# A change to a kernel

A Trainium2 kernel in Tile. Each change is traced through the code before it is run; then its result is given, and at the end why.

## The inputs

From the reference program:

~~~python
kernel_name = 'mk_gnn_resnorm_d1_gnn_r8_718a2d'
~~~

The reference program's inputs, by name, type and shape:

~~~text
x: float32 [6250, 64]
src: int32 [206250]
dst: int32 [206250]
edge_attr_64: float32 [206250, 64]
L0_gnn_Wq: float32 [3, 64, 64]
L0_gnn_bq: float32 [3, 64]
L0_gnn_Wk: float32 [3, 64, 64]
L0_gnn_bk: float32 [3, 64]
L0_gnn_Wv: float32 [3, 64, 64]
L0_gnn_bv: float32 [3, 64]
L0_gnn_We: float32 [3, 64, 64]
L0_gnn_Ws: float32 [3, 64, 64]
L0_gnn_bs: float32 [3, 64]
L0_gnn_ln_gamma: float32 [2, 64]
L0_gnn_ln_beta: float32 [2, 64]
~~~

## The kernel

This version passes the check below. Parts that the changes do not touch are left out, as marked.

~~~python
from contextlib import ExitStack
import concourse.bass as bass
import concourse.tile as tile
from concourse import mybir
from concourse.bass import ds
from concourse.masks import make_identity
from concourse._compat import with_exitstack
F32 = mybir.dt.float32
I32 = mybir.dt.int32
BF16 = mybir.dt.bfloat16
FP16 = mybir.dt.float16
F32R = mybir.dt.float32r
# ... lines 13 to 20 left out
CH = T * P
# ... lines 22 to 25 left out
W = 32
BITS = 5
FAR = 2.0**100
GS = 4
LB = 4
TC = 6
CE = TC * P
HT = TC // 2
HE = HT * P
FB = 4
KB = 4
WB = 8
NW = 8
# ... lines 39 to 41 left out
CELLS = 2 * NW - 1
HALF = NW // 2
GC = 16
ROWS = 8
PICKS = ((8,), (12, 14), (12, 14))
# ... lines 47 to 68 left out
):
    nc = tc.nc
    N = out.shape[0]
    NB = x.shape[0] // P
    NC = dst.shape[0]
    GS = 4
    groups = [(g, min(GS, NB - g)) for g in range(0, NB, GS)]
    J = -(-NC * NB // P)
    const = ctx.enter_context(tc.tile_pool(name="const", bufs=1))
# ... lines 78 to 86 left out
    for i, (w, b) in enumerate(((Wv, bv), (Wk, bk), (Ws, bs))):
        cols = slice(i * D, (i + 1) * D)
        nc.sync.dma_start(wcat[:, :, cols], w.rearrange("l i o -> i l o"))
        nc.scalar.dma_start(bcat[:, :, cols], b.partition_broadcast(P))
# ... lines 91 to 121 left out
    with tc.tile_pool(name="plan", bufs=1) as plan:
        NK = -(-NC // P)
        rows = plan.tile([P, NK, CH], I32, name="rows")
# ... lines 125 to 128 left out
        for k in range(NK):
            n = min(P, NC - k * P)
            nc.sync.dma_start(rows[:n, k, :], dst[k * P : k * P + n, :])
            nc.vector.tensor_reduce(first[:n, k : k + 1], rows[:n, k, :], AX.X, ALU.min)
            nc.vector.tensor_reduce(last[:n, k : k + 1], rows[:n, k, :], AX.X, ALU.max)
# ... lines 134 to 178 left out
        pair = plan.tile([P, J], F32, name="pair")
        nc.gpsimd.iota(pair, pattern=[[1, J]], base=0, channel_multiplier=J, allow_small_or_imprecise_dtypes=True)
# ... lines 181 to 183 left out
        nc.vector.tensor_scalar(of_c, pair, shift[:, 0:1], None, ALU.add)
        for b in range(NB - 1):
            past = plan.tile([P, J], F32, tag="past", bufs=2, name="past")
            nc.vector.tensor_scalar(past, pair, end[:, b : b + 1], None, ALU.is_ge)
# ... lines 188 to 197 left out
    total = nc.values_load(
# ... lines 199 to 201 left out
        skip_runtime_bounds_check_because="a sum of NB counts of at most NC each",
# ... lines 203 to 218 left out
    for layer in range(L):
        table = dram.tile([NB * P, 2 * D], F32, name=f"table{layer}")
        with tc.tile_pool(name=f"node{layer}", bufs=2) as work:
# ... lines 222 to 253 left out
        with tc.tile_pool(name=f"ahead{layer}", bufs=1) as ahead, tc.tile_pool(name=f"edge{layer}", bufs=2) as work:
# ... lines 255 to 276 left out
            def attend(pipe, iv, loaded):
                feat, to, _ = loaded
# ... lines 279 to 294 left out
                p_s = ps("s")
                nc.tensor.matmul(p_s, q, featT, start=True, stop=True)
# ... lines 297 to 299 left out
                nc.vector.tensor_tensor_reduce(
                    out=score,
                    in0=p_s,
# ... lines 303 to 333 left out
        with tc.tile_pool(name=f"post{layer}", bufs=2) as work:
# ... lines 335 to 364 left out
    with tc.tile_pool(name="end", bufs=1) as work:
# ... lines 366 to 403 left out
):
    nc = tc.nc
    N = out.shape[0]
    NB = x.shape[0] // P
    tiles = dst.shape[0] * T
# ... lines 409 to 412 left out
    NK = -(-NC // P)
# ... lines 414 to 419 left out
    for g, n in groups:
        f = min(1.0, (g + n) * P / N)
        slack = 1.0 + 6.0 * (NC * CE * f * (1.0 - f)) ** 0.5 / CE
        done.append(min(NC, int(-(-f * NC // 1) + slack)))
# ... lines 424 to 428 left out
    const = ctx.enter_context(tc.tile_pool(name="const", bufs=1))
# ... lines 430 to 433 left out
    feats = ctx.enter_context(tc.tile_pool(name="feats", bufs=FB))
    tos = ctx.enter_context(tc.tile_pool(name="tos", bufs=2))
    turns = ctx.enter_context(tc.tile_pool(name="turns", bufs=1))
    ahead = ctx.enter_context(tc.tile_pool(name="ahead", bufs=3))
    work = ctx.enter_context(tc.tile_pool(name="work", bufs=2))
    small = ctx.enter_context(tc.tile_pool(name="small", bufs=3))
    gates = ctx.enter_context(tc.tile_pool(name="gates", bufs=4 * LB))
    nodes = ctx.enter_context(tc.tile_pool(name="nodes", bufs=2))
    early = ctx.enter_context(ExitStack())
    sorts = early.enter_context(tc.tile_pool(name="sorts", bufs=2))
    stock = [early.enter_context(tc.tile_pool(name="picks0", bufs=2))]
# ... lines 445 to 451 left out
    def placed(layer, k):
        return k < NT and (layer > 0 or k >= U0)
    def picked(layer, k):
        if not placed(layer, k) or k < LEAD[layer]:
# ... lines 456 to 469 left out
    def fetch(layer, k):
        c0, m = batches[k]
        feat = feats.tile([P, LB * TC * 2 * D], F32, name="feat")
        if layer or placed(layer, k):
            half = feat[:, LB * TC * D :]
            if layer and placed(layer, k):
# ... lines 476 to 481 left out
        if not placed(layer, k):
# ... lines 483 to 491 left out
    def depth(n):
        return [(n // 2 + 1 - pair) // 2 for pair in range(LB // 2)]
# ... lines 494 to 516 left out
        pending.extend((layer, k, c) for c in range(batches[k][1]))
    def release(layer, upto, copy=nc.vector.tensor_copy):
        while pending and pending[0][0] == layer and pending[0][1] * LB + pending[0][2] < upto:
            layer, k, c = pending.pop(0)
# ... lines 521 to 537 left out
    rows = [start[:, k * CE : (k + 1) * CE].bitcast(I32) for k in range(NK)]
    nc.vector.memset(rows[NK - 1], N)
    for k in range(NK):
# ... lines 541 to 543 left out
        nc.sync.dma_start(rows[k][:whole, :], dst[e0 : e0 + whole * CE].rearrange("(c e) -> c e", e=CE))
        if whole < n:
            e0 += whole * CE
            nc.sync.dma_start(
                rows[k][whole:n, : REST * P], dst[e0 : e0 + REST * P].rearrange("(c e) -> c e", e=REST * P)
# ... lines 549 to 585 left out
    def locate(k, m):
        half = HE // 2
        for i in range(4):
            at = slice(k * CE + i * half, k * CE + (i + 1) * half)
            room = nodes.tile([P, 2, GS, P], F32, name="w", bufs=1).rearrange("p h j c -> p (h j c)")
            place = room[:, :half]
            bits = room[:, half : half + (BITS + 1) * half // 2].bitcast(BF16)
# ... lines 593 to 615 left out
        for at in (j * (BITS + 1), P + j * W):
# ... lines 617 to 628 left out
    for k in range(NK):
        n = min(P, NC - k * P)
        nc.vector.tensor_reduce(span[:n, k, 0:1], rows[k][:n, :], AX.X, ALU.min)
        nc.vector.tensor_reduce(span[:n, k, 1:2], rows[k][:n, :], AX.X, ALU.max)
# ... lines 633 to 638 left out
    def mask_out(k):
        n = min(P, NC - k * P)
        nc.vector.tensor_scalar(
            start[:n, k * CE : (k + 1) * CE], rows[k][:n], float(N), span[:n, k, 0:1], ALU.min, ALU.subtract
        )
    eq = const.tile([D, L, P], F32, name="eq")
    be = const.tile([P, L], F32, name="be")
    def widen(i):
# ... lines 647 to 649 left out
        room = nodes.tile([P, GS * P], F32, name="qs", bufs=1)
        e, wqT = room[:D, :P], room[:D, P : P + D]
# ... lines 652 to 668 left out
    def judge():
        for _ in range(3):
# ... lines 671 to 707 left out
    left = const.tile([1, CELLS, 2 * GC], BF16, name="left")
# ... lines 709 to 718 left out
    def tools():
# ... lines 720 to 735 left out
            bound[:, 2:CELLS:2], ruler[:, : NW - 1], float(STEP), float(WB * P), ALU.mult, ALU.add
        )
        nc.vector.memset(left[:, 0], 0.0)
        at = [ident[:, i::W] for i in range(ROW_K + 1)]
        nc.vector.scalar_tensor_tensor(keyc[:, 0], at[ROW_H], float(P), at[ROW_P], ALU.mult, ALU.add)
        whole = small.tile([P, LB], F32, name="whole", bufs=1)
        nc.vector.scalar_tensor_tensor(whole, at[ROW_H], float(KB), at[ROW_K], ALU.mult, ALU.add)
        nc.vector.scalar_tensor_tensor(pickc[:, 0], whole, float(P), at[ROW_P], ALU.mult, ALU.add)
        nc.vector.tensor_copy(pickc[:, 1], at[ROW_K])
        for row in (keyc, pickc[:, 1:]):
            for j in range(2):
                nc.vector.tensor_copy(row[:, 1, j::2], row[:, 0, 1 - j :: 2])
        for stamp in stamps:
            nc.vector.memset(stamp, 0.0)
            nc.vector.memset(stamp[:, :, ROW_ONE], 1.0)
    marks = {}
    def mark(g):
        c0 = g * GC
        m = min(GC, NT * LB - c0)
        n = m * TC
        H = 2 * m
        k, r0 = c0 // P, c0 % P
        S = src_b[:, c0 * TC : c0 * TC + n]
        misc = sorts.tile([P, ROWS, GC * TC], BF16, name="misc")[:, :, :n]
        pos = sorts.tile([P, GC * TC], F32, name="pos")[:, :n]
        room = sorts.tile([P, NW + 2, GC * TC], F32, name="spare", bufs=1)
        spare = room[:, :, :n]
        wide = room[:, :NW].rearrange("p r c -> p (r c)")
        past = wide.bitcast(BF16).rearrange("p (q i h) -> p q i h", q=2 * NW, i=HT)[:, :, :, :H]
        ranks = wide.bitcast(FP16).rearrange("p (i q h) -> p i q h", q=2 * NW, i=HT)[:, :, :, :H]
        kinds = sorts.tile([P, CELLS, HT, 2 * GC], BF16, name="kinds", bufs=1)[:, :, :, :H]
        flags = sorts.tile([P, 4, GC * TC], BF16, name="flags", bufs=1)
        adds = flags.rearrange("p r (i h) -> p r i h", i=HT)[:, :, :, :H]
        sofar = small.tile([1, NW, 2 * GC], F32, name="sofar", bufs=1)[:, :, :H]
        by = "p (h i) -> p h i"
        across = "p (h i) -> p i h"
        r, u, v = spare[:, NW], spare[:, NW + 1], spare[:, 0]
        nc.vector.tensor_tensor(
            past,
            S.rearrange(across, i=HT).unsqueeze(1).to_broadcast([P, CELLS + 1, HT, H]),
            bound.unsqueeze(2).unsqueeze(3).to_broadcast([P, CELLS + 1, HT, H]),
            ALU.is_ge,
        )
        yield
        nc.vector.tensor_tensor(kinds, past[:, :CELLS], past[:, 1:], ALU.subtract)
# ... lines 781 to 786 stand in the diff
        over = left[:, :, :H]
        yield
        for w in range(NW):
            nc.vector.scalar_tensor_tensor(
                sofar[:, w], total[:, 2 * w], -float(QUOTA), over[:, 2 * w], ALU.add, ALU.add
            )
            if w < NW - 1:
                nc.vector.scalar_tensor_tensor(
                    over[:, 2 * w + 2], sofar[:, w], 0.0, total[:, 2 * w + 1], ALU.min, ALU.add
                )
            if w % 3 == 2:
                yield
# ... lines 799 to 811 stand in the diff
        nc.vector.tensor_tensor(ranks[:, :, :4], ranks[:, :, :4], ranks[:, :, 4:NW], ALU.add)
        nc.vector.tensor_tensor(ranks[:, :, :2], ranks[:, :, :2], ranks[:, :, 2:4], ALU.add)
        nc.vector.tensor_tensor(r.rearrange(across, i=HT), ranks[:, :, 0], ranks[:, :, 1], ALU.add)
        yield
        el, back = [flags[:, i, :n] for i in range(2)]
        nc.vector.tensor_scalar(el, r, float(QUOTA), None, ALU.is_lt)
        nc.vector.tensor_scalar(back, r, 0.0, None, ALU.is_lt)
        nc.vector.scalar_tensor_tensor(r, u, float(QUOTA), r, ALU.mult, ALU.add)
        which, turned = spare[:, 2].bitcast(I32), spare[:, 3]
        nc.vector.scalar_tensor_tensor(which, back, -1.0, u, ALU.mult, ALU.add)
        nc.vector.tensor_scalar(which, which, 1, None, ALU.bitwise_and)
        nc.vector.tensor_scalar(turned, which, -2.0 * QUOTA, float(QUOTA), ALU.mult, ALU.add)
        nc.vector.tensor_tensor(turned, turned, odd[:, :n], ALU.mult)
        nc.vector.tensor_tensor(r, r, turned, ALU.add)
        yield
        pa = ps("a")
        taken = pa[:, :n].rearrange(by, i=HT)
        ends_up = el.rearrange(by, i=HT)
# ... lines 830 to 835 stand in the diff
        wide = spare[:, 1]
        nc.scalar.copy(wide, el)
        nc.vector.copy_predicated(pos, wide.bitcast(I32), r)
        yield
        whole = [spare[:, 2 + i].bitcast(I32) for i in range(2)]
        nc.vector.scalar_tensor_tensor(v, u, -float(STEP), S, ALU.mult, ALU.add)
        nc.vector.scalar_tensor_tensor(whole[1], back, float(STEP), v, ALU.mult, ALU.add)
        nc.scalar.copy(whole[0], S)
        nc.vector.copy_predicated(whole[0], wide.bitcast(I32), whole[1])
        nc.vector.tensor_scalar(whole[1], whole[0], P - 1, None, ALU.bitwise_and)
        nc.scalar.copy(misc[:, ROW_P - 1], whole[1])
        yield
        shift_by = P.bit_length() - 1
        other = [u.bitcast(I32), r.bitcast(I32)]
        nc.vector.tensor_scalar(other[0], whole[0], shift_by + KB.bit_length() - 1, None, ALU.logical_shift_right)
        nc.scalar.copy(misc[:, ROW_H - 1], other[0])
        nc.vector.tensor_scalar(other[1], whole[0], shift_by, KB - 1, ALU.logical_shift_right, ALU.bitwise_and)
        nc.scalar.copy(misc[:, ROW_K - 1], other[1])
        yield
        pn = ps("a")
        w0 = r0 // W * W
        wide = min(W, NC - k * P - w0)
        place = pn[:, : TC * wide].rearrange("p (t c) -> p c t", t=TC)[:, r0 - w0 : r0 - w0 + m]
        for t in range(TC):
            nc.tensor.transpose(
                pn[:, t * wide : (t + 1) * wide],
# ... lines 862 to 867 stand in the diff
            nc.vector.tensor_scalar(row, v, 2.0**b, None, ALU.is_ge)
            if b:
                nc.vector.scalar_tensor_tensor(v, row, -(2.0**b), v, ALU.mult, ALU.add)
            if b == 2:
                yield
        marks[g] = misc, pos
        yield
    moved = set()
    crossed = set()
    class Part:
        def __init__(self, move, h, i):
            self.move, self.h, self.i = move, h, i
        def load(self):
            h = self.h
            self.raw = sorts.tile([P, 2, HT * D], F32, name="raw", bufs=5)
            e0 = (self.move.c0 + 2 * self.i) * CE
            mine = ea[e0 : e0 + 2 * CE].rearrange("(c h t p) d -> h p c t d", c=2, h=2, p=P)[h]
            for c in range(2):
                nc.sync.dma_start(self.raw[:, c].rearrange("p (t d) -> p t d", d=D), mine[:, c])
        def prepare(self, stage):
            def upper(whole):
                return whole.bitcast(BF16)[:, :, 1::2]
            if stage == 0:
                self.rest = sorts.tile([P, 2, HT * D], F32, name="rest", bufs=2)
                nc.vector.tensor_tensor(self.rest, self.raw, upper(self.raw), ALU.subtract)
            elif stage == 1:
                end = sorts.tile([P, 2, HT * D], BF16, name="end", bufs=2)
                nc.vector.tensor_tensor(end, self.rest, upper(self.rest), ALU.subtract)
                self.thirds = upper(self.raw), upper(self.rest), end
    class Move:
        def __init__(self, k, n):
            self.k, self.c0 = k, k * LB
            self.eT = [None, None]
            self.stamp = stamps[n % 2]
            self.hits = {}
            self.parts = [Part(self, h, i) for h in range(2) for i in range(2)]
        def impress(self):
            misc, self.pos = marks[self.c0 // GC]
            self.at = (self.c0 % GC) * TC
            spots = slice(self.at, self.at + LB * TC)
            nc.vector.tensor_copy(self.stamp[:, :, :BITS], misc[:, :BITS, spots].rearrange("p r c -> p c r"))
            nc.vector.tensor_copy(
                self.stamp[:, :, ROW_P : ROW_K + 1], misc[:, BITS:, spots].rearrange("p r c -> p c r")
            )
        def row(self, h, i, t):
# ... lines 913 to 917 left out
        def products(self, h, i, t):
            if not t:
                self.px = ps("x")
                if i:
                    self.pm = ps("m")
            for part in range(3):
                for j in range(2):
                    nc.tensor.matmul(
                        self.px[j * D : (j + 1) * D, :HE],
                        self.parts[2 * h + i].thirds[part][:, j, t * D : (t + 1) * D],
                        self.hits[h, 2 * i + j, t],
                        start=(t == 0 and part == 0),
                        stop=(t == HT - 1 and part == 2),
                    )
            if i:
                for c in range(LB):
                    nc.tensor.matmul(
                        self.pm[c * W : (c + 1) * W, :HE],
                        self.stamp[:, c * TC + h * HT + t, :],
                        self.hits.pop((h, c, t)),
                        start=(t == 0),
                        stop=(t == HT - 1),
                    )
            if t == HT - 1:
                self.drain(h, i)
        def drain(self, h, i):
            def halves(t):
# ... lines 945 to 947 left out
            if i:
                if not h:
                    self.to = sorts.tile([P, CE], BF16, name="to", bufs=1)
                nc.scalar.copy(halves(self.to), spread(self.pm))
            if not h:
                self.eT[i] = sorts.tile([P, CE], F32, name="eT")
            nc.scalar.copy(halves(self.eT[i]), spread(self.px))
# ... lines 955 to 957 left out
        def across(self, i, h):
# ... lines 959 to 963 left out
            if placed(0, self.k):
# ... lines 965 to 971 left out
            if not placed(0, self.k):
# ... lines 973 to 978 left out
        def shade(self, h):
# ... lines 980 to 982 left out
            cols = slice(h * HE, (h + 1) * HE)
            nc.tensor.matmul(pm[:, :HE], codeW, self.to[:, cols], start=True, stop=True)
            nc.scalar.copy(self.mask[:, cols], pm[:, :HE])
# ... lines 986 to 1029 left out
    def sorter():
# ... lines 1031 to 1034 left out
        for move in moves:
            g = move.c0 // GC
            if g not in [a for a, _ in marked]:
                marked.append((g, move))
# ... lines 1039 to 1044 left out
        yield from mark(marked.pop(0)[0])
# ... lines 1046 to 1050 left out
        opened.append(True)
        yield
        marking = iter(())
        for n, move in enumerate(moves):
            if marked and (n + 2 >= len(moves) or moves[n + 2] is marked[0][1]):
                marking = mark(marked.pop(0)[0])
            for s in range(n * 4 * HT, (n + 1) * 4 * HT):
                part, t = steps[s]
                if part is move.parts[3] and not t and n + 1 < len(moves):
                    for _ in marking if moves[n + 1].c0 // GC not in marks else ():
# ... lines 1061 to 1067 left out
                move.products(part.h, part.i, t)
# ... lines 1069 to 1084 left out
    held = []
    lacking = []
    def split(w, y):
        at = w % HALF * WB
# ... lines 1089 to 1100 left out
            yield
    SLOTS = NK * CE // (WB * D)
    def reload(layer):
        while held and (len(held) > 1 or not lacking):
            split(*held.pop(0))
        if not lacking:
            return
        w = lacking[0]
        if all((layer - 1, g) in written for g, _ in groups if g * P < w * STEP + WB * P):
            lacking.pop(0)
            y = start[:, w % SLOTS * WB * D :][:, : WB * D].rearrange("p (j d) -> p j d", d=D)
            nc.sync.dma_start(y, range_of(layer, w))
            held.append((w, y))
    class Picker:
        def __init__(self, layer):
            self.layer = layer
            self.room = 4 if layer else 2
            self.plan = {k: depth(picked(layer, k)) for k in range(len(batches)) if picked(layer, k)}
            self.todo = [(k, t) for k in self.plan for t in range(self.plan[k][0])]
            self.free = list(range(self.room))
            self.hots = {}
            self.which = {}
            self.quarter = 0
            self.swaps = []
            self.late = []
            self.ready = set(keys)
        def aim(self):
            while self.free and self.todo and (self.layer, self.todo[0][0]) in self.ready:
                k, t = self.todo.pop(0)
                n = 2 * sum(t < most for most in self.plan[k]) * P
                if k not in self.which:
                    m = NP * LB
                    which = small.tile([P, m, KB], F32, name="which", bufs=2)
                    nc.vector.tensor_tensor(
                        which,
                        kbs[:, k].rearrange("p v c -> p (v c)").unsqueeze(2).to_broadcast([P, m, KB]),
                        four[:, :KB].unsqueeze(1).to_broadcast([P, m, KB]),
                        ALU.is_equal,
                    )
                    self.which[k] = which
                at = self.free.pop(0)
                hot = stock[0].tile([P, NH, LB * P], F32R, name=f"hot{at}", bufs=1)[:, :, :n]
                first = t * LB * P
                for h in range(NH):
                    nc.vector.tensor_scalar(
# ... lines 1146 to 1153 stand in the diff
                nc.scalar.copy(spare, those[:, 0])
                nc.scalar.copy(those[:, 0], those[:, 1])
                nc.scalar.copy(those[:, 1], spare)
# ... lines 1157 to 1163 stand in the diff
            for b in range(1, KB):
                nc.vector.copy_predicated(
                    found,
                    which[:, first : first + 2, b].bitcast(I32).unsqueeze(2).to_broadcast([P, 2, D]),
                    px[:, :, b],
# ... lines 1169 to 1188 stand in the diff
                        those, b0 = parts[w // HALF], w % HALF * WB
                        for h in range(NH):
                            for i in range(2):
                                nc.tensor.matmul(
                                    px[:, v].rearrange("p b d -> p (b d)"),
                                    hot[:, h, (2 * pair + v) * P : (2 * pair + v + 1) * P],
                                    those[:, i, b0 + h * KB : b0 + (h + 1) * KB, :].rearrange("p b d -> p (b d)"),
# ... lines 1196 to 1204 stand in the diff
    def late():
        for g, n in groups + [(NB, 1)]:
            for h in range(2):
                nc.scalar.dma_start(
                    tables[h][g * P : (g + n) * P, :].rearrange("(b p) c -> p b c", p=P),
                    empty.unsqueeze(1).to_broadcast([P, n, R]),
                )
            if g == 0:
                nc.scalar.dma_start(ve[:D], Wv.rearrange("l i o -> i l o"))
                nc.scalar.dma_start(ve[D:P], We.rearrange("l i o -> i l o"))
                nc.scalar.dma_start(bvb, bv.partition_broadcast(P))
                nc.scalar.dma_start(gb[:, :, 0, :], gamma.partition_broadcast(P))
                nc.scalar.dma_start(gb[:, :, 1, :], beta.partition_broadcast(P))
            elif g // GS < L:
                widen(g // GS)
            yield
        for k in range(1, NK):
            mask_out(k)
            yield
        yield from locate(NK - 1, NC - (NK - 1) * P)
    def project(layer, g, n, y):
        pt = ps("a")
        for j in range(n):
            nc.tensor.transpose(pt[:D, j * P : (j + 1) * P], y[:, j, :], ident)
        xT = nodes.tile([D, GS * P], F32, name="xT", bufs=1)
        nc.vector.tensor_copy(xT[:, : n * P], pt[:D, : n * P])
        yield
        pe = ps("a")
        nc.tensor.matmul(pe[:, : n * P], eq[:, layer, :], xT[:, : n * P], start=True, stop=True)
        qs = nodes.tile([P, GS * P], F32, name="qs", bufs=1)
        nc.scalar.activation(qs[:, : n * P], pe[:, : n * P], AF.Identity, bias=be[:, layer : layer + 1])
        if layer:
            yield
        nc.sync.dma_start(qq[:, g * P : (g + n) * P], qs[:, : n * P])
        yield
        pk = ps("g")[:, : n * (D + 1)].rearrange("p (j c) -> p j c", j=n)
        for j in range(n):
            nc.tensor.matmul(pk[:, j, :], xT[:, j * P : (j + 1) * P], ws[:, layer, :], start=True, stop=True)
        skip = nodes.tile([P, GS, D + 1], F32, name="skip", bufs=1)[:, :n]
        nc.vector.tensor_tensor(skip, pk, sb[:, layer : layer + 1, :].to_broadcast([P, n, D + 1]), ALU.add)
        yield
        nc.sync.dma_start(skS[:, g : g + n, :], skip)
    def begin(g, n):
        y = entered.get(g)
        if y is None:
# ... lines 1250 to 1272 left out
    def finish(layer, g, n):
# ... lines 1274 to 1284 left out
        if not at_end and g + 2 * GS > NB:
            for _ in range(3):
# ... lines 1287 to 1376 left out
    class Unit:
        def __init__(self, layer, c, m):
            self.layer, self.c, self.m = layer, c, m
            self.rows = m * W
            self.k = c // LB
            self.tiles = size(self.k)
            self.cols = self.tiles * P
            self.halves = [slice(0, HE), slice(HE, self.cols)]
            self.q = ahead.tile([P, LB * W], F32, name="q")
            self.placed = placed(layer, self.k)
            self.plain = not layer and not self.placed
        def shade(self):
            if self.placed:
                self.mask = tos.tile([P, CE], BF16, name="shade")
                nc.sync.dma_start(self.mask, maskS[self.k])
        def cover(self):
            n = self.m * (BITS + 1)
            self.mask = tos.tile([P, CE], BF16, name="shade")
            to = self.mask
            nc.sync.dma_start(to[:n, :], places[self.c : self.c + self.m].rearrange("c b e -> (c b) e"))
            for cols in self.halves:
                w = cols.stop - cols.start
                pc = ps("a")
                nc.tensor.matmul(pc[: self.rows, :w], codeT[:n, : self.rows], to[:n, cols], start=True, stop=True)
                nc.scalar.copy(self.mask[: self.rows, cols], pc[: self.rows, :w])
        def ask(self):
            self.b = []
            for j in range(self.m):
                b = nc.values_load(
# ... lines 1406 to 1409 left out
                    skip_runtime_bounds_check_because="the least of a chunk's nodes, NB*128 at most",
                )
                self.b.append(b)
# ... lines 1413 to 1415 left out
        def across(self):
            self.featT = []
            if not self.placed:
                self.cover()
            self.more()
        def more(self):
            j = len(self.featT)
            if j == self.m:
                return
            self.featT.append(work.tile([P, CE], F32, name="featT", bufs=6))
            if not self.plain:
                self.turned(j, True)
        def turned(self, j, back):
            kept = eaS[self.c + j, :, : self.cols]
            here = self.featT[j][D:, : self.cols]
            if back:
                nc.sync.dma_start(here, kept)
            else:
                nc.sync.dma_start(kept, here)
        def turn(self, j):
            self.more()
            if self.plain:
                for cols in self.halves:
                    pt = ps("a")
                    w = cols.stop - cols.start
                    for t in range(w // P):
                        rows = self.feat(j)[:, cols.start // P + t].rearrange("p h d -> p (h d)")
                        nc.tensor.transpose(pt[:, t * P : (t + 1) * P], rows, ident)
                    nc.scalar.copy(self.featT[j][:, cols], pt[:, :w])
                return
            pt = ps("a")
            n = self.tiles // 2
            assert 2 * n == self.tiles
            rows = self.feat(j)[:, :, 0].rearrange("p t d -> p (t d)")
            for t in range(n):
                nc.tensor.transpose(pt[:, t * P : (t + 1) * P], rows[:, 2 * t * D : 2 * (t + 1) * D], ident)
            featT = self.featT[j][:D, : self.cols].rearrange("d (i h e) -> d i h e", h=2, e=P)
            for h in range(2):
                nc.scalar.copy(
                    featT[:, :, h, :], pt[h * D : (h + 1) * D, : n * P].rearrange("d (i e) -> d i e", e=P)
                )
        def scores(self, h, bank):
            n, cols = self.rows, self.halves[h]
            w = cols.stop - cols.start
            p_s = ps(bank)
# ... lines 1461 to 1466 stand in the diff
                self.part = work.tile([P, R], F32, name="part", bufs=3)
                self.prob = work.tile([P, CE], F32, name="prob", bufs=1)
                self.top = small.tile([P, 2], F32, name="most")
            nc.vector.tensor_tensor_reduce(
                out=self.prob[:n, cols],
                in0=p_s[:n, :w],
                in1=self.mask[:n, cols],
                scale=1.0,
                scalar=self.top[:n, 0:1] if h else M_INIT,
                op0=ALU.add,
                op1=ALU.max,
                accum_out=self.top[:n, h : h + 1],
            )
            if not h:
                return
            neg = self.part[:n, P : P + 1]
            nc.vector.tensor_scalar(neg, self.top[:n, 1:2], -1.0, -M_INIT, ALU.mult, ALU.min)
            nc.scalar.activation(
                self.prob[:n, : self.cols],
                self.prob[:n, : self.cols],
                AF.Exp,
                bias=neg,
                accum_out=self.part[:n, P + 1 : P + 2],
            )
        def weights(self, h, bank):
            n, cols = self.rows, self.halves[h]
            t0, m = h * HT, (cols.stop - cols.start) // P
            p_t = ps(bank)[:, : m * P].rearrange("p (t n) -> p t n", t=m)
            for t in range(m):
                at = (t0 + t) * P
                nc.tensor.transpose(p_t[:, t, :n], self.prob[:n, at : at + P], ident[:n, :n])
            if not h:
                self.probT = work.tile([P, TC, P], F32, name="probT", bufs=1)
            nc.scalar.copy(self.probT[:, t0 : t0 + m, :n], p_t[:, :, :n])
        def sums(self):
            p_g = ps("g")[:, :P]
            batch = loaded[self.layer, self.k]
            for t in range(self.tiles):
                for j in range(self.m):
                    rows = slice(j * W, (j + 1) * W)
                    nc.tensor.matmul(
                        p_g[rows, :].rearrange("n (h d) -> n h d", h=2),
                        self.probT[:, t, rows],
                        batch[:, j, t],
                        start=(t == 0),
                        stop=(t == self.tiles - 1),
                    )
            nc.scalar.copy(self.part[: self.rows, :P], p_g[: self.rows, :])
# ... lines 1515 to 1529 left out
    for _ in first:
        pass
    for _ in rest:
# ... lines 1533 to 1536 left out
    active.append(begin(*groups[1]))
    active.append(divide())
    active.append(late())
    active.append(judge())
    advance()
    sorting = sorter()
    waiting = [begin(g, n) for g, n in groups[2:]]
    chunks = {}
    NU = len(units)
    def ask(layer, u):
        if u < NU:
            chunks[layer, u] = Unit(layer, *units[u])
            chunks[layer, u].ask()
    rooms = [(0, k) for k in range(2, FB)]
    def serve():
        while rooms:
            layer, k = rooms[0]
            if k < NU:
                if not (layer, k) in loaded:
                    fetch(layer, k)
                if not layer and placed(0, k) and k not in moved:
                    return
                await_turn(layer, k)
            elif layer + 1 < L and k - NU < FB:
                if not layer and k - NU not in crossed:
                    return
                fetch(layer + 1, k - NU)
            rooms.pop(0)
    def room(layer, k):
        rooms.append((layer, k))
        serve()
    def move(n):
        for _ in range(n):
            next(sorting, None)
            serve()
    keys = {}
    def decode(layer, k):
        n = picked(layer, k) if k < NT else 0
        if n and (layer, k) not in keys and (layer or k in moved):
            room = max(PICKS[layer]) * P
            keys[layer, k] = stock[0].tile([P, room], FP16, name="keys")
            nc.sync.dma_start(
                keys[layer, k][:, : n * P],
                keyS[k].rearrange("t c e -> (t c e)")[: n * P].partition_broadcast(P),
            )
    class Line:
        def __init__(self, layer):
            self.layer = layer
            self.todo = list(zip(done, groups))
            self.stored = self.summed = 0
        def sums(self, u):
# ... lines 1588 to 1601 stand in the diff
                self.stored = u + 1
            ended = sum(units[self.stored - 1]) if self.stored else 0
            while self.todo and self.todo[0][0] <= ended:
                ending.append(finish(self.layer, *self.todo.pop(0)[1]))
    def step(n=1):
        for _ in range(n):
            advance()
    current = [0]
    def close_up(n=1):
        step(n)
        for _ in range(n):
            advance(ending)
        if lacking or held:
            reload(current[0] + 1)
    ask(0, 0)
    chunks[0, 0].across()
    chunks[0, 0].shade()
    serve()
    for layer in range(L):
        line = Line(layer)
        assert not picked(layer, 0)
        def free(u, j):
            lead = 2 * LB if not layer else min(2 * LB, LB + u)
            release(layer, u * LB + j + (0 if not layer else 1) + lead, nc.scalar.copy)
        picker = Picker(layer)
        for u in range(NU - 2):
            this = chunks[layer, u]
            picking = picker.batch(u + 1)
            n = picked(layer, u + 1)
            n //= 2
            pace = 0 if layer else 6 if u < 3 else 3
# ... lines 1633 to 1652 stand in the diff
                        line.store()
# ... lines 1654 to 1665 stand in the diff
                    line.weights(u - 1, 1)
# ... lines 1667 to 1672 stand in the diff
                decode(layer, k)
        picker.flush()
        more = layer + 1 < L
        for _ in sorting:
            pass
        serve()
        assert not picker.todo and not picker.hots
        if more:
            current[0] = layer
            lacking.extend(range(NW))
            if not layer:
                early.close()
                stock[0] = ctx.enter_context(tc.tile_pool(name="picks", bufs=2))
                parts.append(stock[0].tile([P, 2, HALF * WB, D], F32R, name="parts", bufs=1))
# ... lines 1687 to 1692 stand in the diff
        line.scores(u - 1, 1, "m")
        ask(layer, u + 1)
        last = chunks[layer, u + 1]
        last.across()
        last.shade()
        close_up()
        full.turn(1)
        free(u, 1)
        line.store()
        line.weights(u - 1, 0)
        close_up()
        full.turn(2)
        free(u, 2)
        line.weights(u - 1, 1, "x")
        full.turn(3)
        free(u, 3)
        free(u, 4)
        assert not pending
        close_up()
# ... lines 1712 to 1717 stand in the diff
        line.weights(u, 0)
        line.weights(u, 1, "x")
        close_up()
# ... lines 1721 to 1732 stand in the diff
            decode(layer + 1, 0)
            decode(layer + 1, 1)
            decode(layer + 1, 2)
            ask(layer + 1, 0)
            chunks[layer + 1, 0].across()
            chunks[layer + 1, 0].shade()
        while active or len(ending) > 1:
            close_up()
        while ending and (not more or (layer, groups[-1][0]) not in written):
            close_up()
        if more:
            assert all((layer, g) in written for g, n in groups)
            for k in range(FB):
                if (layer + 1, k) not in loaded:
                    fetch(layer + 1, k)
                if k:
                    await_turn(layer + 1, k)
                else:
                    gather_all(layer + 1, k)
            while lacking or held:
                reload(layer + 1)
            while ending:
                close_up()
def kernel_body(tc: tile.TileContext, *args):
    nc = tc.nc
    with tc.tile_pool(name="flag", bufs=1) as pool:
        irregular = pool.tile([1, 1], I32, name="irregular")
        with tc.manual_schedule(engines={ENG.PE, ENG.DVE, ENG.Activation, ENG.SP, ENG.Pool}):
            main_path(tc, *args, irregular)
        flag = nc.values_load(irregular[0:1, 0:1], min_val=0, max_val=1, skip_runtime_bounds_check_because="a comparison")
        with tc.If(flag > 0):
            general_path(tc, *args)
_W = ["Wq", "bq", "Wk", "bk", "Wv", "bv", "We", "Ws", "bs", "ln_gamma", "ln_beta"]
def kernel(**inputs):
    import numpy as np
    import concourse.bacc as bacc
    from concourse.bass_utils import run_bass_kernel_spmd
    x, src, dst, ea = (np.asarray(inputs[n]) for n in ("x", "src", "dst", "edge_attr_64"))
    N, E = x.shape[0], src.shape[0]
    NP, NC = -(-N // P) * P, -(-E // CH)
    EP = NC * CH
    arrays = {
        "x": np.concatenate([x, np.zeros((NP - N, D), x.dtype)]),
        "src": np.ascontiguousarray(
            np.concatenate([src, np.zeros(EP - E, src.dtype)]).reshape(NC, T, P).transpose(2, 0, 1).reshape(P, NC * T)
# ... lines 1778 to 1785 left out
    args = [nc.dram_tensor(n, a.shape, mybir.dt.from_np(a.dtype), kind="ExternalInput").ap() for n, a in arrays.items()]
    args.append(nc.dram_tensor("out_0", (N, D), F32, kind="ExternalOutput").ap())
# ... lines 1788 to 1791 left out
~~~

## The check

Each version is built for the chip and then run in the instruction-level simulator with its race detector on. The run must end, and the outputs must be finite and agree with the reference within bounds. A version can fail by a data race, a semaphore race, a deadlock, NaN or inf, wrong values, a read of memory that it has not written, or a refusal by the build. The simulator fills memory that was never written with NaN and refuses most reads of bytes that still belong to an earlier tile. Tile gives a tile its slot at its first write; tiles of one tag take their slots in the order in which the code first writes them, while other ready work may be reordered; a deadlock over slots is found when the kernel is built.

## Change 1, to the kernel above

~~~diff
--- before.py
+++ after.py
@@ -781,6 +781,7 @@
         nc.vector.tensor_tensor(adds, past[:, 1:NW:2], past[:, NW + 1 :: 2], ALU.add)
         nc.vector.tensor_tensor(adds[:, :2], adds[:, :2], adds[:, 2:], ALU.add)
         nc.vector.tensor_tensor(u.rearrange(across, i=HT), adds[:, 0], adds[:, 1], ALU.add)
+        yield
         total = ps("a")[0:1, : CELLS * H].rearrange("o (q h) -> o q h", q=CELLS)
         for j in range(HT):
             nc.tensor.matmul(total, ones[:, 0:1], kinds[:, :, j], start=(j == 0), stop=(j == HT - 1))
@@ -799,13 +800,14 @@
         nc.vector.tensor_scalar(over[:, 1:CELLS:2], sofar[:, : NW - 1], 0.0, None, ALU.min)
         nc.vector.tensor_reduce(few[:, : NW - 1, g], over[:, 2:CELLS:2], AX.X, ALU.min)
         nc.vector.tensor_reduce(few[:, NW - 1 :, g], sofar[:, NW - 1 :], AX.X, ALU.min)
+        yield
         for i in range(HT):
             before = ps("a")[:, : CELLS * H].rearrange("p (q h) -> p q h", q=CELLS)
             nc.tensor.matmul(before, ones[0:1, :], over, start=True, stop=False)
             for j in range(i + 1):
                 nc.tensor.matmul(before, ones if j < i else tri, kinds[:, :, j], start=False, stop=(j == i))
+            yield
             nc.vector.tensor_tensor(ranks[:, i, :CELLS], before, kinds[:, :, i], ALU.mult)
-            yield
         nc.vector.tensor_tensor(
             ranks[:, :, : NW - 1], ranks[:, :, : NW - 1], ranks[:, :, NW:CELLS], ALU.add
         )
@@ -830,6 +832,7 @@
         for i in range(HT):
             for j in range(i + 1):
                 nc.tensor.matmul(taken[:, :, i], ones if j < i else tri, ends_up[:, :, j], start=(j == 0), stop=(j == i))
+        yield
         nc.vector.tensor_tensor(
             pos.rearrange(by, i=HT), spot.unsqueeze(1).to_broadcast([P, H, HT]), taken, ALU.subtract
         )
@@ -862,6 +865,7 @@
                 start[w0 : w0 + wide, k * CE + t * P : k * CE + (t + 1) * P],
                 ident[w0 : w0 + wide, w0 : w0 + wide],
             )
+        yield
         nc.vector.tensor_copy(v.rearrange("p (c t) -> p c t", t=TC), place)
         for b in reversed(range(BITS)):
             row = misc[:, b]
@@ -1146,8 +1150,8 @@
                         hot[:, h], keys[self.layer, k][:, first : first + n], rank[:, h : h + 1], None, ALU.is_equal
                     )
                 self.hots[k, t] = at, hot
-        def swap(self):
-            while self.swaps:
+        def swap(self, left=0):
+            while len(self.swaps) > left:
                 k, pair, n = self.swaps.pop(0)
                 those = loaded[self.layer, k][P // 2 :, 2 * pair : 2 * pair + 2, :n, 0]
                 spare = stock[0].tile([P, n, D], F32, name="swap", bufs=2)[P // 2 :]
@@ -1157,7 +1161,7 @@
         def evacuate(self):
             if not self.late:
                 return
-            k, pair, t, px, which, _ = self.late.pop()
+            k, pair, t, px, which = self.late.pop()
             found = loaded[self.layer, k][:, 2 * pair : 2 * pair + 2, t, 0]
             nc.scalar.copy(found, px[:, :, 0])
             first = t * LB + 2 * pair
@@ -1169,20 +1173,17 @@
                 )
             if t == self.plan[k][pair] - 1:
                 self.swaps.append((k, pair, t + 1))
-        def clear(self, bank):
-            if self.late and self.late[0][-1] == bank:
-                self.evacuate()
         def flush(self):
             self.evacuate()
             self.swap()
         def batch(self, k):
             for pair, most in enumerate(self.plan.get(k, ())):
                 for t in range(most):
-                    self.swap()
-                    self.evacuate()
+                    if not self.layer:
+                        self.swap()
                     self.aim()
                     at, hot = self.hots[k, t]
-                    bank = "x" if self.layer else "pssp"[self.quarter]
+                    bank = "x" if self.layer else "ppsp"[self.quarter]
                     px = ps(bank).rearrange("p (s b d) -> p s b d", s=2, b=KB)
                     for v in range(2):
                         w = t * WT + v
@@ -1196,9 +1197,13 @@
                                     start=(h == 0 and i == 0),
                                     stop=(h == NH - 1 and i == 1),
                                 )
-                    self.late.append((k, pair, t, px, self.which[k], bank))
+                    self.late.append((k, pair, t, px, self.which[k]))
                     if not any(t < more for more in self.plan[k][pair + 1 :]):
                         self.free.append(self.hots.pop((k, t))[0])
+                    if self.layer:
+                        due = len(self.swaps)
+                        self.evacuate()
+                        self.swap(len(self.swaps) - due)
                     self.aim()
                     yield
             self.which.pop(k, None)
@@ -1461,6 +1466,11 @@
             for j in range(self.m):
                 rows = slice(j * W, (j + 1) * W)
                 nc.tensor.matmul(p_s[rows, :w], self.q[:, rows], self.featT[j][:, cols], start=True, stop=True)
+            self.scored = p_s
+        def most(self, h):
+            n, cols = self.rows, self.halves[h]
+            w = cols.stop - cols.start
+            p_s = self.scored
             if h and self.plain and self.k >= NT:
                 self.turned(0, False)
             if not h:
@@ -1588,14 +1598,22 @@
             if u < 0:
                 return
             chunks[self.layer, u].sums()
-            room(self.layer, u + FB)
             self.summed = u + 1
+        def refill(self, u):
+            if u >= 0:
+                room(self.layer, u + FB)
         def weights(self, u, h, bank="p"):
             if u >= 0:
                 chunks[self.layer, u].weights(h, bank)
-        def scores(self, u, h, bank="s"):
+        def products(self, u, h, bank="s"):
             if u >= 0:
                 chunks[self.layer, u].scores(h, bank)
+        def most(self, u, h):
+            if u >= 0:
+                chunks[self.layer, u].most(h)
+        def scores(self, u, h, bank="s"):
+            self.products(u, h, bank)
+            self.most(u, h)
         def store(self):
             for u in range(self.stored, self.summed):
                 chunks[self.layer, u].store()
@@ -1633,20 +1651,21 @@
             while not opened:
                 move(1)
             line.sums(u - 2)
-            picker.clear("s")
-            line.scores(u - 1, 0)
+            line.products(u - 1, 0)
             if waiting:
                 active.append(waiting.pop(0))
             for j in range(LB):
                 picker.quarter = j
                 if j == 2:
-                    picker.clear("p")
                     line.weights(u - 1, 0)
                 this.turn(j)
+                if j == 0:
+                    line.refill(u - 2)
                 free(u, j)
                 if j == 0:
                     if layer:
-                        line.scores(u - 1, 1, "m")
+                        line.most(u - 1, 0)
+                        line.products(u - 1, 1, "m")
                     close_up()
                 else:
                     if j == 1:
@@ -1654,12 +1673,18 @@
                     step()
                 a, b = -(-n * j // LB), -(-n * (j + 1) // LB)
                 move(pace - pace // 2)
+                if not layer and j < 2:
+                    line.most(u - 1, j)
                 for _ in range(b - a):
                     next(picking, None)
                 move(pace // 2)
+                if not layer:
+                    picker.evacuate()
                 if j == 0:
-                    if not layer:
-                        line.scores(u - 1, 1)
+                    if layer:
+                        line.most(u - 1, 1)
+                    else:
+                        line.products(u - 1, 1)
                     ask(layer, u + 1)
                     chunks[layer, u + 1].across()
                 if j == 2:
@@ -1667,6 +1692,8 @@
                     chunks[layer, u + 1].shade()
                     decode(layer, u + 2)
             assert next(picking, None) is None
+            if any(not pair for _, pair, *_ in picker.swaps):
+                picker.flush()
             picker.ready.update(keys)
             picker.aim()
             for k in range(u + 2, u + 4):
@@ -1687,6 +1714,7 @@
         u = NU - 2
         full = chunks[layer, u]
         line.sums(u - 2)
+        line.refill(u - 2)
         line.scores(u - 1, 0)
         full.turn(0)
         free(u, 0)
@@ -1712,6 +1740,7 @@
         line.scores(u, 0)
         line.scores(u, 1, "m")
         line.sums(u - 1)
+        line.refill(u - 1)
         line.store()
         close_up()
         last.turn(0)
@@ -1721,12 +1750,14 @@
         line.scores(u + 1, 0)
         line.scores(u + 1, 1, "m")
         line.sums(u)
+        line.refill(u)
         line.store()
         close_up()
         line.weights(u + 1, 0)
         line.weights(u + 1, 1, "x")
         close_up()
         line.sums(u + 1)
+        line.refill(u + 1)
         line.store()
         close_up()
         if more:
~~~

### Trace

1. The hunks, in order.
- `mark`: a `yield` before `total = ps("a")`, one before the `before` loop, one moved between the `before` matmuls and their reader, one between the `taken` matmuls and `pos`, one between the `pn` transposes and the copy of `place`. PSUM tag "a".
- `swap(left=0)` keeps the last `left` entries of `swaps`.
- `late` entries lose `bank`; `clear` is removed.
- `batch`: layer 0 only swaps at the head of a step and no longer evacuates there; its banks go from "pssp" to "ppsp"; later layers evacuate and swap right after the matmuls.
- `Unit.scores` splits into matmuls (`self.scored = p_s`) and `most`.
- `Line.sums` loses `room`, which becomes `refill`; pool `feats`, `bufs=FB` = 4.
- Main loop: `products`/`most` separated, `picker.evacuate()` once per quarter at layer 0, a conditional `flush`, `refill` calls in the tail.

2. Ordering model. `main_path` runs under `tc.manual_schedule` on all five engines, so each queue is taken in written order. A PSUM slot taken anew before the reader of its earlier tile is written can make a cycle: the new writer waits for the release, and the cycle closes where the reader sits behind a dependent of the new writer. The body of `ps` and the `bufs` of each tag are left out. The use of `clear("s")` and `clear("p")` in the passing code indicates one slot for those tags.

3. Tag "s" at layer 0, one trip u. `products(u-1,0)` takes "s" before the loop. At j=0 `most(u-1,0)` reads it before any pick; picks at j=0 use "p"; then `products(u-1,1)` takes "s". At j=1 `most(u-1,1)` reads it, picks use "p". At j=2 picks use "s", after that read. Is `self.scored` overwritten early? `products(u-1,1)` comes after `most(u-1,0)`, so each `most` gets its own half. The tag closes.

4. Tag "p" at layer 0. j=0 pick, evacuated by `picker.evacuate()` in the same quarter; j=1 likewise; j=2 `weights(u-1,0)` takes "p" and copies out inside the call, then `weights(u-1,1)` at the end of j=2; j=3 pick, evacuated before the next trip. `weights(u-1,0)` reads `prob`, written by `most(u-1,1)` at j=1, earlier.

5. Can two picks fall in one quarter at layer 0, so that `late` holds two entries and a tag is retaken unread? `PICKS[0]` is `(8,)`; where `picked` returns that 8, `n //= 2` gives 4, and `-(-4*j//4)` gives a,b = (0,1),(1,2),(2,3),(3,4): one step a quarter. `depth(8)` is [(4+1-0)//2, (4+1-1)//2] = [2,2], four steps, in agreement. The final `next(picking, None)` only pops `which`. With `self.room` = 2, hots (k,0),(k,1) are freed at steps 3 and 4, unchanged. `late` never exceeds one entry.

6. Swaps at layer 0. Steps of a batch with 8 picked: (pair 0,t 0),(0,1),(1,0),(1,1). The evacuation at j=1 appends the pair-0 swap, which runs at the head of the j=2 step. The evacuation at j=3 appends the pair-1 swap. No pair-0 entry remains, so no flush for such a batch. The pair-1 swap runs at the head of the next batch's first step, in j=0 after `turn(0)`; pair 1 covers chunks 2 and 3, first read at `turn(2)`. If the next batch has no steps, nothing swaps until `picker.flush()` after the loop, which is in time only where that batch is the one turned in the tail; the rule in `picked` that decides this is left out. The earlier version left the last pick in `late` in the same situation, a longer delay than now.

7. Later layers, n = 12 or 14: `depth(12)` = [3,3], `depth(14)` = [4,3]. Each step evacuates its own "x" tile at once. `due = len(self.swaps)` then `swap(len - due)` pops exactly the older entries. For [3,3]: step 3 appends the pair-0 swap with due 0 and keeps it; step 4 has due 1 and runs it; step 6 appends pair 1, which step 1 of the next batch runs at j=0, ahead of `turn(2)`. A batch ending on pair 0 is caught by the `flush` test. `products(u-1,0)` on "s" is read at j=0 before `products(u-1,1,"m")`, which `most(u-1,1)` reads at the end of j=0; `pace` is 0 there, so `Move` does not take "m" in between. `close_up()` runs while "m" is held; whether `finish` takes "m" is left out.

8. Tag "a" across the new yields. While `before`, `pa` or `pn` is held, other code can run: `turn` at layer 0 takes `ps("a")` once, or twice when `plain`; `cover` twice; `project` once per step. Each of these reads its own tile at once. With k slots, a foreign allocation needs the slot of `before` only while the other k - 1 are held by tiles not yet read, and its PE writer then waits for the `ranks` multiply on DVE. The cycle forms only if that multiply is queued behind something that depends on the blocked PE work. Between two `move` calls across quarters lie `picker.evacuate()`, `this.turn(j)`, `free` and `step()`, and between the two of one quarter `line.most`; `most` on DVE depends on PE matmuls. At j=0 to j=1: `products(u-1,1)` precedes `turn(1)`, so `most(u-1,1)` needs nothing behind the blocked transposes, but `project` in `step()` has a DVE copy of its own `pt`, which would close a cycle if its slot were the held one. How often `marking` advances per sorter step, and the slot count of "a", are left out. The first `mark` runs by `yield from` under `while not opened: move(1)`, where only `serve()` runs between steps and no "a" tile appears in its printed lines. Even without a cycle on DVE, `Move.products` on PE behind the blocked writer feeds later sorter steps, which the multiply does not need. The suspicion stays open, not shown.

9. `refill`. `room(layer, u+FB)` for batch u-2 now follows `turn(0)` of batch u; it fetches batch u+2 into the slot that `sums(u-2)` has read, still earlier in the order. The picks write into batch u+2 in trip u+1. `line.refill(u - 2)` returns for negative u as `sums` did. All four tail `sums` calls gain a `refill`, so the count of `rooms` entries is unchanged. `free(u, j)` follows the refill, so `pending` entries added by `serve` are seen in the same quarter.

10. `most` at h=0 allocates `part`, `prob`, `top` later than before. `prob` (`bufs=1`) of u-2 was read by `weights(u-2,1)` in the previous trip; operands and engines are unchanged. No new tiles are added.

11. Weighing. Tags "s", "p", "x", the swaps and `refill` close on printed lines. The riskiest new access is the read of `before` after the moved `yield`, where a shortage of "a" slots would give a deadlock at build; each foreign "a" user reads its tile at once, and no printed line forces the cycle. The forecast is a pass, with deadlock the main alternative.

Verdict before the run: it passes the check (chance of passing: 60 in 100).

### Result

The version deadlocked.

~~~text
DeadlockException: Deadlock detected!
Tile shade_1631 (needed by I-1632, InstDMACopy from kernel.py::1401) is waiting for a slot of tag 'shade' (without tag= or offset=, a tile's tag is its name) of pool 'tos' (bufs=2); all of that tag's slots are held by shade_507, shade_820.
If the tiles on a line above must be live at the same time, raise bufs= for their tag or give some of them another tag.
  line 1819, in kernel: with tile.TileContext(nc) as tc:
~~~

## Trying a fix

The message says that `shade_1631`, first written by the DMA at line 1401, gets no slot in `tos` (bufs=2), held by `shade_507` and `shade_820`. Counting from the printed numbering, 1401 is the load of `places` in `cover()`. An unplaced unit takes its mask there, called from `across()` at j=0. By order the three are likely the masks of units 0, 1 and 2, in trip u=1. The change left only `products(u - 1, 1)` ahead of that `across()` and put `most(u - 1, 1)`, the last reader of mask u-1, in quarter j=1. So masks u-1, u and u+1 overlap. `most` likely stands on DVE behind work fed by the blocked queues. The repair tried here orders the new mask after that reader. `shade()` at j=2 already does so for placed units and follows every `across()`, so `cover()` belongs there; the split scores stay and no buffer is added.

~~~diff
--- before.py
+++ after.py
@@ -1395,4 +1395,6 @@
                 self.mask = tos.tile([P, CE], BF16, name="shade")
                 nc.sync.dma_start(self.mask, maskS[self.k])
+            else:
+                self.cover()
         def cover(self):
             n = self.m * (BITS + 1)
@@ -1421,6 +1423,4 @@
         def across(self):
             self.featT = []
-            if not self.placed:
-                self.cover()
             self.more()
         def more(self):
~~~

At j=2 both `most` calls of unit u-1 are written, so one of the two mask slots can be released, and the new mask, that of unit u+1, is ready before `most(u + 1, 0)` two trips on. No tile is added. The two `ps("a")` tiles of `cover` move from j=0 to j=2, where a `mark` tile held across a yield could still meet them. That shortage, hidden so far, is the main risk; a pass is slightly likelier. Chance of passing: 62 in 100.

The patched version passed the check.

The run confirms that `cover()` at j=2 closes the deadlock; the patched version was not run on a chip. The patch cures the fault for the check and keeps the split. It gives up the early mask load. A third `tos` slot is another place, its space not shown. "left only `products(u - 1, 1)`" is false: `most(u - 1, 0)` also precedes `across()`. The DVE link was a guess.

## Why change 1 failed

The rule comes from the code and the message: under `tc.manual_schedule`, as step 2 reads it, the queues keep written order, and a slot frees only after its tile's last use, here the read `in1=self.mask[:n, cols]`. A third first write placed ahead of that reader can therefore close a cycle.

Before the change, `line.scores(u - 1, 1)` contained that read and stood ahead of `across()`, so at most two masks overlapped.

On a chip. The build stops while the instructions are being ordered, so no program exists and nothing reaches a chip.

The trace in hindsight. No step visited pool `tos`. Step 3 followed `most(u-1,1)` to j=1, checked only its PSUM input and ended "The tag closes." Step 10 listed `part`, `prob`, `top` and said "operands and engines are unchanged", which says nothing of how long a later read keeps its other operands alive. The operand `in1=self.mask[:n, cols]`, the line `tos = ... bufs=2` and `if not self.placed: self.cover()` inside `across()` are all printed, so the live masks at the end of j=0 could be counted.

Step 2 stated the right cycle but applied it to PSUM slots only. Step 8 noted that `cover` takes "a" twice and passed over the `tos.tile(..., name="shade")` in the same function. Its open suspicion about the moved `yield` on tag "a", which step 11 called the riskiest access, did not come true in the check: the patched version keeps those yields and passes. The counts of steps 5 to 7 recount correctly where `picked` returns 8, 12 or 14.

To carry over. When a change defers an instruction in a manually scheduled Tile loop, list every tile it reads or writes, SBUF as well as PSUM, and count the live tiles of each tag against `bufs` at every allocation it now follows, including allocations on a conditional path inside helper methods. A count above `bufs` means a wait; it is a deadlock only where the deferred use waits in turn for work behind that allocation.
